# A change to a kernel

A Trainium2 kernel in raw Bass. Each change is traced through the code before it is run; then its result is given, and at the end why.

## The inputs

The reference program's inputs, by name, type and shape:

~~~text
L0_attn_a_hidden_states: float32 [8, 256, 256]
L0_attn_a_wq: float32 [256, 256]
L0_attn_a_wk: float32 [256, 256]
L0_attn_a_wv: float32 [256, 256]
L0_attn_a_wo: float32 [256, 256]
L0_attn_a_bern_u: float32 [1, 16]
L0_attn_b_wq: float32 [256, 3072]
L0_attn_b_wkv_a: float32 [256, 128]
L0_attn_b_wkv_b: float32 [64, 4096]
L0_attn_b_wo: float32 [2048, 256]
L0_attn_b_kv_norm_scale: float32 [64]
L0_ffn_W_gate: float32 [16, 256]
L0_ffn_W_qkv: float32 [768, 256]
~~~

## The kernel

This version passes the check below. Parts that the changes do not touch are left out, as marked.

~~~python
import itertools
from contextlib import ExitStack
import concourse.bass as bass
from concourse import mybir
B, T, D, H = 8, 256, 256, 16
P = 128
NT = T // P
NC = D // P
HD = D // H
NOPE, ROPE, VD, LORA = 128, 64, 128, 64
QH = NOPE + ROPE
SB, RB = T // 10, T // 2
E_TOK = T - RB
KA = SB + RB
KA_PAD = RB + 32
KA_EVEN = KA + KA % 2
G = 4
VC = 32
STK, STK_F = 96, 98
STEPS, OCT, N_PT = 12, 8, 12
# ... lines 21 to 24 left out
FLT_MAX = 3.4028234663852886e38
BIG = 1.0e4
EPS_LN, EPS_RMS = 1e-5, 1e-6
SCALE_B = QH ** -0.5
C_ID, C_MASK = 0, P
C_COS, C_SIN, C_COSK, C_SINK = 2 * P, 2 * P + T, 2 * P + 2 * T, 2 * P + 2 * T + KA_PAD
C_HM = C_SINK + KA_PAD
C_DESC = C_HM + NC * H
C_COSB = C_DESC + H
C_SINB = C_COSB + NT * ROPE
C_END = C_SINB + NT * ROPE
C_ALL = C_END + 2 * T
# ... lines 37 to 53 stand in the diff
    ALU = mybir.AluOpType
    ACT = mybir.ActivationFunctionType
# ... lines 56 to 58 left out
    with ctx:
        def sb(name, shape, dt=f32, stack=ctx):
            return stack.enter_context(nc.sbuf_tensor(name, shape, dt))
        def sem(name):
            return ctx.enter_context(nc.semaphore(name))
        x_all = sb("x_all", [P, B * NT * D])
        cst = sb("cst", [P, C_END])
# ... lines 66 to 68 left out
        big_pos = sb("big_pos", [P, 1])
        big_neg = sb("big_neg", [P, 1])
# ... lines 71 to 77 left out
        x_hi = sb("x_hi", [P, NC, TX], f32r)
        x_lo = sb("x_lo", [P, NC, TX], f32r)
        f_hi = sb("f_hi", [P, NC, F_COLS], f32r)
        f_lo = sb("f_lo", [P, NC, F_COLS], f32r)
        q_hi = sb("q_hi", [P, NC, T], f32r)
        q_lo = sb("q_lo", [P, NC, T], f32r)
        q_stack = [sb(f"q_stack{i}", [STK_F, H, T], f32r) for i in range(2)]
# ... lines 85 to 89 left out
        weights = sb("weights", [P, 12 * 3 * P])
# ... lines 91 to 93 left out
        k48 = sb("k48", [P, NT, 3 * HD], f32r)
# ... lines 95 to 97 left out
        arena = sb("arena", [P, ARENA])
        ident = cst[:, C_ID:C_ID + P]
        probs = weights[:, 0:4 * 3 * P].rearrange("p (h k) -> p h k", h=4)
        probsT = weights[:, 4 * 3 * P:].rearrange("p (h q) -> p h q", h=8)
        ps = [ctx.enter_context(nc.psum_tensor(f"bank{i}", [P, 512], f32)) for i in range(8)]
# ... lines 103 to 112 stand in the diff
        s_arena = sem("arena_initialised")
        s_split, s_fsplit = sem("a_weights_split"), sem("f_weights_split")
        s_low, s_expo = sem("a_weights_low"), sem("exponent_filled")
# ... lines 116 to 131 stand in the diff
                     qr_dve=4, qr_out=4, q_got=128, normed=2 * H, wo_ps=H // 2, scores=H, maxed=H,
                     exp=H, pT_ps=H, copied=H, oT=H // 2, o_ps=H // 2)
        def at(s, name, b, n):
            per = s["per"][name]
            return s[name], b * per + ((s["past"] + 1) * per + n)
        def wait_apart(eng, signal, value):
            eng.wait_ge(signal, value)
        def wait_since(eng, s, name, b, n):
            signal, value = at(s, name, b, n)
            if value > 0:
                eng.wait_ge(signal, value)
# ... lines 143 to 146 left out
        def halves(p):
            return p[:, :].rearrange("p (t d) -> p t d", t=2)
        scope_a, scope_b, scope_c = ExitStack(), ExitStack(), ExitStack()
        a_hi = sb("a_hi", [P, NC, A_COLS], f32r, scope_a)
        a_lo = sb("a_lo", [P, NC, A_COLS], f32r, scope_a)
        wo_a = sb("wo_a", [P, NC, D], f32, scope_a)
        ka_stack = [sb(f"ka_stack{i}", [STK_F, H, KA_PAD], f32r, scope_a) for i in range(2)]
        k_hi = sb("k_hi", [P, NC, KA_PAD], f32r, scope_a)
        k_lo = sb("k_lo", [P, NC, KA_PAD], f32r, scope_a)
        rep_hi = sb("rep_hi", [P, NC, P], f32r, scope_a)
        rep_lo = sb("rep_lo", [P, NC, P], f32r, scope_a)
# ... lines 158 to 169 left out
        def cut(*shapes):
            lo, views = 0, []
            for shape in shapes:
                n = 1
                for k in shape:
                    n *= k
                v, names = arena[:, lo:lo + n], "abcd"[:len(shape)]
                if len(shape) > 1:
                    v = v.rearrange(f"p ({' '.join(names)}) -> p {' '.join(names)}",
                                    **{k: m for k, m in zip(names[1:], shape[1:])})
                views.append(v)
                lo += n
            assert lo <= ARENA
            return views
        (nm, nm_row, rot1, rot2, krot1, krot2, q_f, k_f, psT, v_big, v_blk, e_row, e_s, q_bd, e_tok, b_row, yT, guard_t,
         guard_z, inf_m, hT, st_f) = cut(
# ... lines 186 to 192 stand in the diff
                (lo,), (2, 2 * OCT), (2, 2, P), (NT, H), (NT, 4), (NT, H), (NT, H), (NT, H), (NT, H), (NT, H), (NT, D),
                (NT, HD), (N_PT - 9, 512))
            return dict(nm=nm, nm_row=nm_row, gate_room=(lg, g_s, g_d, g_e, g_eq, g_hot, g_hotv, g_pick, kv_sh),
                        pT=pT + [pT_more[:, i, :] for i in range(N_PT - 9)])
        sa.update(nm=nm, nm_row=nm_row)
# ... lines 198 to 204 left out
        def pe_staged(c, x):
            return st_pe[:, c, W_ABS:].rearrange("p (h x f) -> p h x f", x=2, f=ROPE // 2)[:, :, x, :]\
# ... lines 207 to 212 stand in the diff
        def mm3(out_ap, lhs, rhs, stop=True):
            (lh, ll), (rh, rl) = lhs, rhs
            steps = [(l, r, c) for c in range(NC) for l, r in ((lh, rh), (lh, rl), (ll, rh))]
            for i, (l, r, c) in enumerate(steps):
                last = nc.tensor.matmul(out_ap, l(c), r(c), start=i == 0, stop=stop and i == len(steps) - 1)
            return last
# ... lines 219 to 274 left out
        def sp_put_shift(s, b, o):
            sp = nc.sync
            for i, name in enumerate(("nm_hi", "nm_lo")):
                sp.wait_ge(*at(s, name, b, o + 1))
                row = STK + i
                sp.dma_start(q_stack[b % 2][row:row + 1, o * OCT:(o + 1) * OCT, :].bitcast(f32)
                             .rearrange("o h q -> o (h q)"),
                             s["nm_row"][0:2 * OCT, i, o, :]).then_inc(s[f"shift{o}"], 16)
# ... lines 283 to 289 stand in the diff
                             part[:, :, :].bitcast(f32)).then_inc(s["q_put"], 16)
        def sp_get_q(s, b, o):
            sp = nc.sync
            sp.wait_ge(*at(s, "q_put", b, 32))
            if s is sf[0] and b < 2:
                sp.wait_ge(*at(sa, "sT_ps", B - 2 + b, (o + 1) * OCT))
            else:
                wait_since(sp, s, "sT_ps", b - 2, (o + 1) * s["per"]["sT_ps"] // 2)
# ... lines 298 to 304 stand in the diff
            act.wait_ge(*at(s, "r_ps", b, o))
            act.activation(oT[:, :, :].rearrange("p i q -> p (i q)"), ps_o[:, :], ACT.Copy).then_inc(s["oT"], 1)
# ... lines 307 to 344 left out
        def there(b):
            return 0 <= b < B
        def bank_heads(k):
            oct_, quad, part = k // 6, k % 6 // 3, k % 3
            h = oct_ * OCT + quad * 4
            return (h, 4, 0) if part == 0 else (h + 2 * (part - 1), 2, 1)
        def item_heads(stack, k):
            o, i = divmod(k, 6)
            heads = stack[:, o * OCT:(o + 1) * OCT, :]
# ... lines 354 to 361 stand in the diff
        @blk.sync
        def _(sp):
            a_cols, f_cols = a_wT.rearrange("(c p) n -> p c n", p=P), f_wT.rearrange("(c p) n -> p c n", p=P)
# ... lines 365 to 416 stand in the diff
                    sp.dma_start(out[ds(b, 1)].rearrange("o (t p) d -> p (o t) d", p=P),
                                 x_batch(b).rearrange("p (t d) -> p t d", t=NT)).then_inc(s_out, 16)
                def step(b, k):
# ... lines 420 to 473 left out
        def _(pool):
# ... lines 475 to 486 stand in the diff
            y_flat = y[:, :, :].rearrange("p t d -> p (t d)")
            zero = g.to_reg(0.0)
            def rotated(b, n):
                r1, r2, f = (rot1, rot2, q_f) if n == "q" else (krot1, krot2, k_f)
                pool.wait_ge(*at(sa, n + "_rot1", b, 1))
                pool.wait_ge(*at(sa, n + "_rot2", b, 1))
                pool.wait_ge(*at(sa, n + "_hi", b, 0))
                pool.wait_ge(*at(sa, "q_last" if n == "q" else "e_ps", b, 0))
                g.tensor_tensor(f, r1, r2, ALU.add).then_inc(sa[n + "_f"], 1)
# ... lines 496 to 502 stand in the diff
                g.tensor_tensor(x_lo[:, :, :], hT, x_hi[:, :, :].bitcast(f32), ALU.subtract).then_inc(sa["x_lo"], 1)
            def clamp(b, o):
# ... lines 505 to 514 stand in the diff
                    clamp(b, 0)
# ... lines 516 to 518 left out
                    pool_rstd(sa, b + 2)
# ... lines 520 to 534 stand in the diff
                def keys_of_f(b):
                    kv_sh = s["gate_room"][-1]
                    pool.wait_ge(*at(s, "k_sel", b, 3))
                    pool.wait_ge(*at(s, "kT_ps", b, 0))
                    g.tensor_copy(k48[:, :, 0:HD], kv_sh).then_inc(s["k48"], 1)
# ... lines 540 to 542 left out
                    g.tensor_copy(k48[:, :, 2 * HD:3 * HD], k48[:, :, 0:HD].bitcast(f32)).then_inc(s["k48"], 1)
                def causal(b, k):
                    n = 2 if k % 6 < 4 else 4
                    part = s["pT"][(STEPS * b + k) % N_PT].rearrange("p (h q) -> p h q", h=n)[:, :, 0:P]
# ... lines 547 to 597 left out
                    step_g(b, k)
# ... lines 599 to 607 stand in the diff
                wait_since(act, sa, "o_ps", b - 1, o + 1)
                if k % 2 == 0:
                    a.activation(pT[o * G + j], p2[0][:, :], ACT.Exp, scale=-1.0).then_inc(sa["exp"], 1)
                else:
                    a.activation(psT[j * VC:(j + 1) * VC, o, :], p2[1][0:VC, :], ACT.Exp, scale=-1.0)\
                        .then_inc(sa["exp"], 1)
            def high(b, n):
# ... lines 615 to 643 stand in the diff
                    act.wait_ge(*at(sa, "v_ps", b + 1, 0))
                    a.activation(rep_hi[:, :, :].rearrange("p c (g k) -> p c g k", g=G),
# ... lines 646 to 651 left out
                if k == 9 and there(b + 1):
                    act.wait_ge(*at(sa, "v_ps", b + 1, 1))
                    wait_since(act, sa, "o_ps", b - 2, 2)
                    a.activation(v_big[:, (b + 1) % 3, :, 0:HD], halves(ps_a)[:, 1, :].rearrange("p (h d) -> p h d", h=H),
# ... lines 656 to 662 stand in the diff
                    act.wait_ge(*at(sa, "wo_ps", b - 2, 0))
                    a.activation(yT, halves(ps_r), ACT.Copy).then_inc(sa["yT"], 1)
# ... lines 665 to 682 left out
            def ffn(s):
                def exp(b, k):
# ... lines 685 to 689 left out
                def step(b, k):
                    if s is sf[0] and (b, k) == (-1, 0):
                        act.wait_ge(s_dfill, N_DVE_FILLS)
# ... lines 693 to 698 stand in the diff
                    if k == 4 and there(b - 2):
# ... lines 700 to 790 left out
        def _(dve):
# ... lines 792 to 806 left out
            def fill_for_f():
# ... lines 808 to 812 left out
                v.tensor_copy(ident_bf[:, :], ident).then_inc(s_dfill, 1)
                v.tensor_copy(mask_bf[:, :], cst[:, C_MASK:C_MASK + P]).then_inc(s_dfill, 1)
                dve.wait_ge(s_dfill, N_DVE_FILLS - 3)
# ... lines 816 to 824 stand in the diff
            for i in range(3):
                v.memset(v_big[:, i], 0.0).then_inc(s_arena, 1)
                v.memset(v_blk[:, i], 0.0).then_inc(s_arena, 1)
            def guard_nan(b, t):
# ... lines 829 to 831 left out
                part = slice(t * D, (t + 1) * D)
                link(sa, "guarded", b, 2 * t + 1, v.tensor_scalar(guard_t[:, part], half, 0.0, None, ALU.max))
                v.scalar_tensor_tensor(guard_z[:, part], half, 0.0, guard_t[:, part],
                                       op0=ALU.min, op1=ALU.add).then_inc(sa["guarded"], 1)
# ... lines 836 to 847 stand in the diff
                    wait_since(dve, sa, "nm_ps", b - 1, k // OCT + 1)
                i = k % OCT * NT
                v.tensor_reduce(nm[:, k // OCT, i:i + NT],
# ... lines 851 to 864 stand in the diff
                dve.wait_ge(*at(sa, "rep", b, 0))
                link(sa, "hT", b, 1, v.tensor_scalar(h_pos[:, :, :], halves(ps_a), 0.0, BIG, ALU.max, ALU.min))
# ... lines 867 to 869 left out
                v.tensor_copy(hT[:, :, T:TX], hT[:, :, 0:TX - T]).then_inc(sa["hT"], 1)
# ... lines 871 to 916 left out
            def add_to_values(b):
                dve.wait_ge(*at(sa, "b_ps", b, 1))
                dve.wait_ge(*at(sa, "v_big", b, 1))
                into = v_big[:, b % 3, :, 0:HD]
                v.tensor_tensor(into, into, spread_bank(b).rearrange("p (h d) -> p h d", h=H),
# ... lines 922 to 941 stand in the diff
                    rotate(b + 1, "k", False)
# ... lines 943 to 945 left out
                    dve_shift_lo(sa, b - 1, 1)
# ... lines 947 to 964 stand in the diff
                    small_values(b + 1)
# ... lines 966 to 1184 left out
                for k in range(STEPS):
                    step_g(b, k)
# ... lines 1187 to 1193 stand in the diff
                    pe.wait_ge(*at(sa, f"q_got{k // OCT}", b, 48))
                    pe.wait_ge(*at(sa, f"k_got{k // OCT}", b, 48))
# ... lines 1196 to 1217 left out
            def attend_a(b, o):
                if b + 1 < B:
                    pe.wait_ge(*at(sa, "nm_lo", b + 1, o + 1))
                elif o == 0:
                    pe.wait_ge(*at(sf[0], "nm_lo", 0, 1))
# ... lines 1223 to 1235 stand in the diff
                last.then_inc(sa["o_ps"], 1)
            def untranspose_a(b, o):
# ... lines 1238 to 1251 left out
            def project_y(b, t):
# ... lines 1253 to 1255 left out
                if b == B - 1:
                    pe.wait_ge(*at(sf[0], "nm_lo", 1, 1))
                for c in range(NC):
# ... lines 1259 to 1285 stand in the diff
                pe.wait_ge(*at(sa, "q_last", b, 2))
                for c in range(NC):
                    last = mm(ps_b[0:H, 0:KA_PAD], q_bd[:, c, :], k_f[:, c, :], start=c == 0, stop=c == NC - 1)
                last.then_inc(sa["e_ps"], 1)
# ... lines 1290 to 1296 stand in the diff
            def keep_busy(n):
                for _ in range(n):
                    mm(p2[1][:, 0:T], ident, cst[:, 0:T], start=True, stop=True)
            def step_a(b, k):
# ... lines 1301 to 1307 stand in the diff
                if (b, k) == (1, 0):
                    pe.wait_ge(s_shift, 4)
                if there(b):
                    scores_a(b, k)
# ... lines 1312 to 1318 stand in the diff
                    untranspose_a(b - 2, 0)
                if k == 1 and there(b - 1):
                    turn_maxima_a(b - 1, 1)
                if k == 3 and there(b - 2):
# ... lines 1323 to 1329 stand in the diff
                if k == 8 and there(b + 1):
# ... lines 1331 to 1350 left out
            def ffn(s):
# ... lines 1352 to 1420 left out
                def prepare_f(b, k):
# ... lines 1422 to 1430 left out
                    elif k == 10:
                        pe.wait_ge(*at(s, "k48", b, 3))
                        for t in range(NT):
                            last = transpose(ps_b[0:3 * HD, t * P:(t + 1) * P], k48[:, t, :].bitcast(f32), ident)
# ... lines 1435 to 1441 stand in the diff
                    if s is sf[0] and (b, k) == (1, 0):
                        pe.wait_ge(*at(sa, "exp", B - 1, H))
# ... lines 1444 to 1600 left out
def constants():
# ... lines 1602 to 1604 left out
    c[:, C_ID:C_ID + P] = np.eye(P, dtype=f)
    c[:, C_MASK:C_MASK + P] = np.where(np.arange(P)[None, :] > np.arange(P)[:, None], f(-1e30), f(0))
# ... lines 1607 to 1614 stand in the diff
                      (C_COSK, np.cos(ang[:, keys]) * k_scale), (C_SINK, np.sin(ang[:, keys]) * sign * k_scale)):
# ... lines 1616 to 1622 stand in the diff
    cos, sin = np.cos(ang), np.sin(ang)
    c[:, C_COSB:C_COSB + NT * ROPE] = np.concatenate([cos, cos], 2).reshape(P, -1)
    c[:, C_SINB:C_SINB + NT * ROPE] = np.concatenate([-sin, sin], 2).reshape(P, -1)
    ang = np.tile((pos[None, :] * inv[:, None]).astype(f), (4, 1))
# ... lines 1627 to 1638 left out
    turned = (np.arange(D) // HD) * HD + (np.arange(D) % HD + HD // 2) % HD
# ... lines 1640 to 1643 left out
    consts, consts16 = constants()
# ... lines 1645 to 1668 left out
~~~

## The check

Each version is built for the chip and then run in the instruction-level simulator with its race detector on. The run must end, and the outputs must be finite and agree with the reference within bounds. A version can fail by a data race, a semaphore race, a deadlock, NaN or inf, wrong values, a read of memory that it has not written, or a refusal by the build. The simulator fills memory that was never written with NaN and refuses most reads of bytes that still belong to an earlier tile.

## Change 1, to the kernel above

~~~diff
--- before.py
+++ after.py
@@ -37,17 +37,17 @@
 F_V, F_K, F_G = D, 2 * D, 3 * D
 F_COLS = 3 * D + H
 TX = T + KA_PAD - RB
-A_COLS = 5 * D
+A_COLS = 3 * D
+A_K, A_V = D, 2 * D
 W_KVA = NOPE
 W_ABS = LORA + ROPE
 W_PE = W_ABS + H * LORA
 W_COLS = W_PE + H * ROPE
 ROPE_SLOTS = {4: 0, 5: 1, 6: 2, 7: 3}
 ABS_SLOTS = {9: 0, 10: 1, 11: 2, 12: 3}
-PROJECTED = {0: ("k", False, 1), 1: ("k", True, 0), 2: ("k", True, 1), 4: ("q", False, 0), 5: ("q", False, 1),
-             6: ("q", True, 0), 7: ("q", True, 1)}
-BUSY = {(-1, 12): 4, (-1, 14): 4, (0, 0): 8, (1, 0): 4}
-GUARD_STEPS = {2: (0, 0), 3: (0, 1), 6: (0, 2), 8: (0, 3), 11: (0, G), 12: (1, 0), 14: (1, 1), 15: (1, 2)}
+PROJECTED = {0: ("k", 1), 1: ("q", 0), 2: ("q", 1)}
+BUSY = {(-2, 11): 6, (-2, 15): 8, (-1, 8): 6, (-1, 10): 4, (-1, 12): 6, (-1, 14): 6, (0, 0): 8, (1, 0): 8}
+GUARD_STEPS = {2: (0, 0), 3: (0, 1), 6: (0, 2), 8: (0, 3), 12: (1, 0), 14: (1, 1), 15: (1, 2)}
 def hybrid_layers_kernel(nc, x_in, a_wT, a_woT, a_u, f_wT, b_wqn, b_wqp, b_wkT, b_wvT, b_wo, b_wkva,
                          b_norm, consts, consts16, out):
     f32, f32r, bf16, i32 = mybir.dt.float32, mybir.dt.float32r, mybir.dt.bfloat16, mybir.dt.int32
@@ -103,10 +103,10 @@
         ps_s, ps_t, ps_o, ps_a, ps_b = ps[0:3], ps[3:5], ps[5], ps[6], ps[7]
         p1, p2, ps_r = ps[0:2], ps[2:4], ps[4]
         scr_q = [nc.dram_tensor(f"scr_q{i}", [D, T], f32, kind="Internal").ap() for i in range(2)]
-        scr_k = [nc.dram_tensor(f"scr_k{i}", [D, KA_PAD], f32, kind="Internal").ap() for i in range(2)]
-        s_const = sem("constants_loaded")
+        s_const, s_rope = sem("constants_loaded"), sem("rotation_tables_loaded")
         s_x0, s_x = sem("first_x_loaded"), sem("x_loaded")
-        s_wk, s_wq, s_wf, s_id = sem("a_keys_loaded"), sem("a_queries_values_loaded"), sem("f_loaded"), sem("identity_loaded")
+        s_wk, s_wq, s_wv = sem("a_keys_loaded"), sem("a_queries_loaded"), sem("a_values_loaded")
+        s_wf, s_id = sem("f_loaded"), sem("identity_loaded")
         s_w = sem("small_weights_loaded")
         s_fill, s_shift = sem("stack_fills_done"), sem("shift_rows_filled")
         s_dfill = sem("dve_fills_done")
@@ -116,16 +116,16 @@
         s_stage = sem("attn_b_weights_staged")
         s_out = sem("out_stored")
         b_rope, b_prep, b_hi, b_lo, b_mvo, b_mask = sem("b_rope"), sem("b_prep"), sem("b_hi"), sem("b_lo"), sem("b_mvo"), sem("b_mask")
-        TURNED = dict(q_hi=1, q_lo=1, q_put=32, q_got0=48, q_got1=48, nm_ps=2, nm_hi=2, nm_lo=2, shift0=32, shift1=32,
+        TURNED = dict(q_hi=1, q_lo=1, q_got0=48, q_got1=48, nm_ps=2, nm_hi=2, nm_lo=2, shift0=32, shift1=32,
                       o_ps=2, oT=2, r_ps=2, y=6)
         def signals(layer, kind, **own):
             per = dict(stats=4, rstd=2, xn=1, xT=1, x_hi=1, x_lo=1, x_done=1, **own)
             return dict(kind=kind, per=per, past=0, **{n: sem(f"{layer}_{n}") for n in per})
-        sa = signals("attn_a", "a", **TURNED, hT=3, q_ps=1, qr_ps=1, q_rot1=1, q_rot2=1, q_f=1, k_ps=1, kr_ps=1,
-                     k_rot1=1, k_rot2=1, k_f=1, k_hi=1, k_lo=1, k_put=32, k_got0=48, k_got1=48, q_last=2, tok_ps=1, e_tok=1, e_ps=1,
+        sa = signals("attn_a", "a", **TURNED, hT=3, q_ps=1, q_swap=1, q_rot1=1, q_rot2=1, q_f=1, k_ps=1, k_swap=1,
+                     k_rot1=1, k_rot2=1, k_f=1, k_hi=1, k_lo=1, k_got0=48, k_got1=48, q_last=2, tok_ps=1, e_tok=1, e_ps=1,
                      e_dve=11, e_exp=3, v_ps=1, v_big=1, v_small=1, b_ps=1, v_done=1, rep=2, s_ps=H, maxed=H,
-                     clamped=2, sT_ps=H, exp=H, guard=10, yT_ps=1, yT=1, wo_ps=NT, guarded=8)
-        sf = [signals("ffn", "f", **TURNED, q_ps=1, kg_ps=2, k_sel=3, k48=3, kT_ps=1, k_stack=1, v_ps=1, v_sel=2,
+                     clamped=2, sT_ps=H, exp=H, guard=8, guard_first=2, yT_ps=1, yT=1, wo_ps=NT, guarded=7)
+        sf = [signals("ffn", "f", **TURNED, q_put=32, q_ps=1, kg_ps=2, k_sel=3, k48=3, kT_ps=1, k_stack=1, v_ps=1, v_sel=2,
                       gate=11, gate_exp=1, s_ps=STEPS, maxed=STEPS, sT_ps=STEPS, exp=STEPS, causal=STEPS)]
         sf.append({**sf[0], "past": B})
         sm = signals("attn_b", "b", kva_ps=1, kva=3, rms=2, k_tok=2, k_odd=1, kT_ps=1, kT=1, qa_ps=4, qa_out=4, qr_ps=4,
@@ -186,7 +186,7 @@
             (2, 2 * OCT), (2, 2, P), (NC, T), (NC, T), (NC, KA_PAD), (NC, KA_PAD), (NC, T), (NC, KA_PAD), (2, 512),
             (3, H, VC), (3, G, G * VC), (KA,), (16,), (NC, H), (D,), (D,), (NC, T), (NT * D,), (NT * D,), (NT * D,),
             (NC, TX), (NC, F_COLS))
-        st_a, = cut((NC, A_COLS))
+        st_a = weights[:, 0:NC * A_COLS].rearrange("p (c n) -> p c n", c=NC)
         pT = [weights[:, i * 512:(i + 1) * 512] for i in range(9)]
         def room(lo):
             _, nm, nm_row, lg, g_s, g_d, g_e, g_eq, g_hot, g_hotv, g_pick, kv_sh, pT_more = cut(
@@ -207,6 +207,11 @@
                 .rearrange("p (g j) f -> p g j f", j=4)
         def pe_columns(w, c, x):
             return w[:, c, W_PE:W_COLS].rearrange("p (g x j f) -> p x g j f", x=2, j=4, f=ROPE // 2)[:, x]
+        def by_head(w, c, n):
+            v = w[:, c, n * D:(n + 1) * D]
+            return v.rearrange("p (g j d) -> p g d j", g=NC, d=HD)
+        def by_feature(w, c, n):
+            return w[:, c, n * D:(n + 1) * D].rearrange("p (g d j) -> p g d j", g=NC, d=HD)
         X, AW, FW, WB = (x_hi, x_lo), (a_hi, a_lo), (f_hi, f_lo), (wb_hi, wb_lo)
         def cols(pair, lo, n):
             return tuple((lambda c, w=w: w[:, c, lo:lo + n]) for w in pair)
@@ -283,7 +288,7 @@
         def sp_put_q(s, b):
             sp = nc.sync
             for o in range(2):
-                sp.wait_ge(*(at(sa, f"q_got{o}", B - 1, 48) if s is sf[0] and b == 0 else at(s, f"q_got{o}", b, 0)))
+                sp.wait_ge(*at(s, f"q_got{o}", b, 0))
             for part, scratch, name in ((q_hi, scr_q[0], "q_hi"), (q_lo, scr_q[1], "q_lo")):
                 sp.wait_ge(*at(s, name, b, 1))
                 sp.dma_start(scratch.rearrange("(c p) t -> p c t", p=P),
@@ -298,7 +303,16 @@
             part = slice(o * OCT, (o + 1) * OCT)
             for row, hl in enumerate((0, 0, 1)):
                 sp.dma_start(q_stack[b % 2][row * HD:(row + 1) * HD, part, :].bitcast(f32),
-                             scr_q[hl].rearrange("(h d) t -> d h t", d=HD)[:, part, :]).then_inc(s[f"q_got{o}"], 16)
+                             scr_q[hl].rearrange("(c d h) t -> d c h t", d=HD, h=OCT)[:, o])\
+                    .then_inc(s[f"q_got{o}"], 16)
+        def sp_stack(b, n, o):
+            sp = nc.sync
+            sp.wait_ge(*at(sa, n + "_lo", b, 1))
+            wait_since(sp, sa, "sT_ps", b - 2, (o + 1) * OCT)
+            stack, n_t, rows = (q_stack, T, (q_hi, q_hi, q_lo)) if n == "q" else (ka_stack, KA, (k_hi, k_lo, k_hi))
+            for row, part in enumerate(rows):
+                sp.dma_start(stack[b % 2][row * HD:(row + 1) * HD, o * OCT:(o + 1) * OCT, 0:n_t].bitcast(f32),
+                             part[:, o, 0:n_t].bitcast(f32)).then_inc(sa[f"{n}_got{o}"], 16)
         def act_out_T(s, b, o):
             act = nc.scalar
             act.wait_ge(*at(s, "o_ps", b, o + 1))
@@ -354,8 +368,8 @@
             if i < 4:
                 return heads.rearrange("p (g j) q -> p g j q", g=2)[:, :, i, :]
             return heads.rearrange("p (g i j) q -> p j g i q", g=2, i=2)[:, :, :, i - 4, P:T]
-        def begin(eng, s):
-            for name, n in s["per"].items():
+        def begin(eng, s, lo=0, step=1):
+            for name, n in list(s["per"].items())[lo::step]:
                 if n:
                     eng.sem_inc(s[name], n)
         blk = ctx.enter_context(nc.Block())
@@ -365,52 +379,35 @@
             sp.dma_start(x_all[:, 0:NT * D].rearrange("p (t d) -> p t d", t=NT),
                          x_in[0].rearrange("(t p) d -> p t d", p=P)).then_inc(s_x0, 16)
             sp.dma_start(cst[:, 0:C_COS], consts[:, 0:C_COS]).then_inc(s_id, 16)
-            sp.dma_start(st_a[:, :, 2 * D:4 * D], a_cols[:, :, 2 * D:4 * D]).then_inc(s_wk, 16)
-            sp.dma_start(cst[:, C_COS:C_END], consts[:, C_COS:C_END]).then_inc(s_const, 16)
-            sp.dma_start(st_a[:, :, 0:2 * D], a_cols[:, :, 0:2 * D]).then_inc(s_wq, 16)
-            sp.dma_start(st_a[:, :, 4 * D:5 * D], a_cols[:, :, 4 * D:5 * D]).then_inc(s_wq, 16)
+            sp.dma_start(st_a[:, :, A_K:A_V], a_cols[:, :, 2 * D:3 * D]).then_inc(s_wk, 16)
+            sp.dma_start(st_a[:, :, 0:A_K], a_cols[:, :, 0:D]).then_inc(s_wq, 16)
+            sp.dma_start(cst[:, C_COS:C_COSB], consts[:, C_COS:C_COSB]).then_inc(s_rope, 16)
+            sp.dma_start(st_a[:, :, A_V:A_COLS], a_cols[:, :, 4 * D:5 * D]).then_inc(s_wv, 16)
             sp.dma_start(cst16[:, 0:D + P], consts16).then_inc(s_const, 16)
             sp.dma_start(cst16[:, D + P:D + P + 1], a_u).then_inc(s_const, 16)
+            sp.dma_start(cst[:, C_COSB:C_END], consts[:, C_COSB:C_END]).then_inc(s_const, 16)
             for b in range(1, B):
                 sp.dma_start(x_all[:, b * NT * D:(b + 1) * NT * D].rearrange("p (t d) -> p t d", t=NT),
                              x_in[b].rearrange("(t p) d -> p t d", p=P)).then_inc(s_x, 16)
             sp.dma_start(wo_a[:, :, :], a_woT.rearrange("(c p) n -> p c n", p=P)).then_inc(s_w, 16)
             sp.dma_start(st_f, f_cols).then_inc(s_wf, 16)
             sp.dma_start(norm_bc[:, :], b_norm.partition_broadcast(P)).then_inc(s_w, 16)
+            begin(sp, sf[0])
             begin(sp, sm)
-            def put_k(b):
-                for o in range(2):
-                    sp.wait_ge(*at(sa, f"k_got{o}", b, 0))
-                for part, scratch, name in ((k_hi, scr_k[0], "k_hi"), (k_lo, scr_k[1], "k_lo")):
-                    sp.wait_ge(*at(sa, name, b, 1))
-                    sp.dma_start(scratch.rearrange("(c p) t -> p c t", p=P),
-                                 part[:, :, :].bitcast(f32)).then_inc(sa["k_put"], 16)
-            def get_k(b, o):
-                sp.wait_ge(*at(sa, "k_put", b, 32))
-                wait_since(sp, sa, "sT_ps", b - 2, (o + 1) * OCT)
-                part = slice(o * OCT, (o + 1) * OCT)
-                for row, hl in enumerate((0, 1, 0)):
-                    sp.dma_start(ka_stack[b % 2][row * HD:(row + 1) * HD, part, 0:KA].bitcast(f32),
-                                 scr_k[hl].rearrange("(h d) t -> d h t", d=HD)[:, part, 0:KA])\
-                        .then_inc(sa[f"k_got{o}"], 16)
             def step_a(b, k):
                 if (b, k) in ((-1, 8), (0, 8)):
                     sp.wait_ge(s_fill, 2 if b < 0 else 4)
                 if k == 0 and there(b):
-                    sp_get_q(sa, b, 1)
-                    get_k(b, 1)
+                    sp_stack(b, "q", 1)
+                    sp_stack(b, "k", 1)
                 if k == 3 and there(b - 1):
                     sp_put_shift(sa, b - 1, 1)
-                if k == 6 and there(b + 1):
-                    put_k(b + 1)
                 if k == 8 and there(b + 1):
-                    get_k(b + 1, 0)
+                    sp_stack(b + 1, "k", 0)
+                if k == 10 and there(b + 1):
+                    sp_stack(b + 1, "q", 0)
                 if k == 11 and there(b):
                     sp_put_shift(sa, b, 0)
-                if k == 11 and there(b + 1):
-                    sp_put_q(sa, b + 1)
-                if k == 12 and there(b + 1):
-                    sp_get_q(sa, b + 1, 0)
             def ffn(s, last_layer):
                 def store(b):
                     sp.wait_ge(*at(s, "x_done", b, 1))
@@ -475,12 +472,15 @@
             g = nc.gpsimd
             g.memset(expo[:, :], -0.5).then_inc(s_expo, 1)
             pool.wait_ge(s_expo, 1)
-            for stack in ka_stack:
-                g.memset(stack[STK:STK_F, :, :].bitcast(f32), -1.0).then_inc(s_shift, 1)
-            pool.wait_ge(s_shift, 2)
-            for stack in ka_stack:
-                g.memset(stack[STK:STK_F, :, KA:KA_PAD].bitcast(f32), 0.0).then_inc(s_shift, 1)
-            pool.wait_ge(s_shift, 4)
+            def fill(stack):
+                g.memset(stack[0:STK, :, :].bitcast(f32), 0.0).then_inc(s_fill, 1)
+            def fill_shifts():
+                for stack in ka_stack:
+                    g.memset(stack[STK:STK_F, :, :].bitcast(f32), -1.0).then_inc(s_shift, 1)
+                pool.wait_ge(s_shift, 2)
+                for stack in ka_stack:
+                    g.memset(stack[STK:STK_F, :, KA:KA_PAD].bitcast(f32), 0.0).then_inc(s_shift, 1)
+                pool.wait_ge(s_shift, 4)
             def residual(s, b, src, ready):
                 pool.wait_ge(*ready)
                 g.tensor_tensor(x_batch(b), x_batch(b), src, ALU.add).then_inc(s["x_done"], 1)
@@ -496,7 +496,8 @@
             def low(b, n):
                 f, hi, lo = (q_f, q_hi, q_lo) if n == "q" else (k_f, k_hi, k_lo)
                 pool.wait_ge(*at(sa, n + "_hi", b, 1))
-                pool.wait_ge(*at(sa, n + "_put", b, 0))
+                for o in range(2):
+                    pool.wait_ge(*at(sa, f"{n}_got{o}", b, 0))
                 g.tensor_tensor(lo[:, :, :], f, hi[:, :, :].bitcast(f32), ALU.subtract).then_inc(sa[n + "_lo"], 1)
             def x_lo_a(b):
                 pool.wait_ge(*at(sa, "x_hi", b, 1))
@@ -505,10 +506,20 @@
                 pool.wait_ge(*at(sa, "maxed", b, (o + 1) * OCT))
                 g.tensor_scalar(nm[:, o, :], nm[:, o, :], CLAMP, -CLAMP, ALU.min, ALU.max).then_inc(sa["clamped"], 1)
             def guard(b, o, j):
-                pool.wait_ge(*at(sa, "exp", b, o * OCT + (2 * j + 1 if j < G else OCT)))
-                p = pT[o * G + j] if j < G else psT[:, o, :]
+                pool.wait_ge(*at(sa, "exp", b, o * OCT + 2 * j + 1))
+                p = pT[o * G + j]
                 g.tensor_scalar(p, p, 0.0, None, ALU.max).then_inc(sa["guard"], 1)
             def step_a(b, k):
+                if (b, k) == (-2, 4):
+                    fill(q_stack[0])
+                if (b, k) == (-2, 6):
+                    fill(ka_stack[0])
+                    fill(q_stack[1])
+                if (b, k) == (-1, 14):
+                    fill(ka_stack[1])
+                    pool.wait_ge(s_fill, 4)
+                    pool.wait_ge(*at(sa, "x_lo", 1, 1))
+                    fill_shifts()
                 if k == 0 and there(b - 1):
                     clamp(b - 1, 1)
                 if k == 8 and there(b):
@@ -520,15 +531,15 @@
                 if k == 6 and there(b + 1):
                     low(b + 1, "k")
                 if k == 7 and there(b - 3):
-                    residual(sa, b - 3, guard_z, at(sa, "guarded", b - 3, 8))
+                    residual(sa, b - 3, guard_t, at(sa, "guarded", b - 3, 7))
+                if k == 7 and there(b + 1):
+                    rotated(b + 1, "q")
                 if k == 9 and there(b + 1):
-                    rotated(b + 1, "q")
-                if k == 10 and there(b + 1):
                     low(b + 1, "q")
-                if k == 13 and there(b + 2):
+                if k == 13 and b > -2 and there(b + 2):
                     x_lo_a(b + 2)
-                if k < 2 and there(b - 2):
-                    guard(b - 2, 1, G - 1 + k)
+                if k == 0 and there(b - 2):
+                    guard(b - 2, 1, G - 1)
                 if k in GUARD_STEPS and there(b - 1):
                     guard(b - 1, *GUARD_STEPS[k])
             def ffn(s):
@@ -599,9 +610,15 @@
         @blk.scalar
         def _(act):
             a = nc.scalar
-            begin(act, sf[0])
+            begin(act, sa, 1, 2)
+            def split_turned(hi, staged, n, signal):
+                for c in range(NC):
+                    last = a.activation(by_feature(hi, c, n), by_head(staged, c, n), ACT.Copy)
+                last.then_inc(signal, 1)
             act.wait_ge(s_wk, 16)
-            a.activation(a_hi[:, :, 2 * D:4 * D], st_a[:, :, 2 * D:4 * D], ACT.Copy).then_inc(s_split, 1)
+            split_turned(a_hi, st_a, 1, s_split)
+            act.wait_ge(s_wq, 16)
+            split_turned(a_hi, st_a, 0, s_split)
             def exp_a(b, k):
                 o, j = k // OCT, k % OCT // 2
                 act.wait_ge(*at(sa, "sT_ps", b, k + 1))
@@ -615,29 +632,27 @@
                 f, hi = (q_f, q_hi) if n == "q" else (k_f, k_hi)
                 act.wait_ge(*at(sa, n + "_f", b, 1))
                 act.wait_ge(*at(sa, n + "_lo", b, 0))
-                act.wait_ge(*at(sa, n + "_put", b, 0))
+                for o in range(2):
+                    act.wait_ge(*at(sa, f"{n}_got{o}", b, 0))
                 a.activation(hi[:, :, :], f, ACT.Copy).then_inc(sa[n + "_hi"], 1)
-            def fill(stack):
-                rows = stack[0:STK, :, :].rearrange("p h t -> p (h t)").rearrange("p (n k) -> p n k", k=P)
-                a.activation(rows, ident[0:STK].unsqueeze(1).to_broadcast([STK, rows.shape[1], P]), ACT.Copy,
-                             scale=0.0).then_inc(s_fill, 1)
+            def swap(b, n):
+                n_t, r, bank = (T, rot2, ps_b) if n == "q" else (KA_PAD, krot2, ps_a)
+                act.wait_ge(*at(sa, n + "_rot1", b, 1))
+                for into, of in ((slice(0, P // 2), slice(P // 2, P)), (slice(P // 2, P), slice(0, P // 2))):
+                    last = a.activation(r[into], halves(bank)[of, :, 0:n_t], ACT.Copy)
+                last.then_inc(sa[n + "_swap"], 1)
             def step_a(b, k):
-                if (b, k) == (-2, 0):
-                    act.wait_ge(s_id, 16)
-                    fill(q_stack[0])
-                if (b, k) == (-2, 15):
-                    fill(ka_stack[0])
-                if (b, k) == (-1, 6):
-                    fill(q_stack[1])
-                if (b, k) == (0, 1):
-                    fill(ka_stack[1])
-                if (b, k) == (-2, 14):
-                    act.wait_ge(s_wq, 32)
-                    for lo, hi in ((0, 2 * D), (4 * D, 5 * D)):
-                        a.activation(a_hi[:, :, lo:hi], st_a[:, :, lo:hi], ACT.Copy).then_inc(s_split, 1)
+                if (b, k) == (-1, 2):
+                    act.wait_ge(s_wv, 16)
+                    a.activation(a_hi[:, :, A_V:A_COLS], st_a[:, :, A_V:A_COLS], ACT.Copy).then_inc(s_split, 1)
+                if k == 2 and there(b + 1):
+                    swap(b + 1, "k")
+                if k == 5 and there(b + 1):
+                    swap(b + 1, "q")
                 if (b, k) == (2, 3):
                     act.wait_ge(s_wf, 16)
-                    a.activation(f_hi[:, :, :], st_f, ACT.Copy).then_inc(s_fsplit, 1)
+                    split_turned(f_hi, st_f, 0, s_fsplit)
+                    a.activation(f_hi[:, :, D:F_COLS], st_f[:, :, D:F_COLS], ACT.Copy).then_inc(s_fsplit, 1)
                 if k == 2 and there(b - 1):
                     act_shift_hi(sa, b - 1, 1)
                 if k == 2 and there(b + 1):
@@ -656,7 +671,7 @@
                                  ACT.Copy).then_inc(sa["v_big"], 1)
                 if k == 10 and there(b):
                     act_shift_hi(sa, b, 0)
-                if k == 10 and there(b + 1):
+                if k == 8 and there(b + 1):
                     high(b + 1, "q")
                 if k == 10 and there(b - 2):
                     act.wait_ge(*at(sa, "yT_ps", b - 2, 1))
@@ -693,6 +708,9 @@
                     if k == 3 and there(b + 1):
                         act.wait_ge(*at(s, "q_ps", b + 1, 1))
                         act.wait_ge(*at(s, "q_put", b + 1, 0))
+                        if s is sf[0] and b + 1 == 0:
+                            for o in range(2):
+                                act.wait_ge(*at(sa, f"q_got{o}", B - 1, 48))
                         a.activation(q_hi[:, :, :], halves(ps_b), ACT.Copy).then_inc(s["q_hi"], 1)
                     if k == 3 and there(b - 1):
                         act_shift_hi(s, b - 1, 1)
@@ -816,9 +834,17 @@
                 for m in v_sh:
                     v.memset(m[:, :, HD:HD + 1], 1.0).then_inc(s_dfill, 1)
                 dve.wait_ge(s_dfill, N_DVE_FILLS)
-            def split_a(lo, hi, n):
-                dve.wait_ge(s_split, n)
-                v.tensor_tensor(a_lo[:, :, lo:hi], st_a[:, :, lo:hi], a_hi[:, :, lo:hi].bitcast(f32),
+            def split_turned(lo, staged, hi, n, signal):
+                for c in range(NC):
+                    last = v.tensor_tensor(by_feature(lo, c, n), by_head(staged, c, n),
+                                           by_feature(hi, c, n).bitcast(f32), ALU.subtract)
+                last.then_inc(signal, 1)
+            def split_a(n):
+                dve.wait_ge(s_split, 2 - n)
+                split_turned(a_lo, st_a, a_hi, n, s_low)
+            def split_values():
+                dve.wait_ge(s_split, 3)
+                v.tensor_tensor(a_lo[:, :, A_V:A_COLS], st_a[:, :, A_V:A_COLS], a_hi[:, :, A_V:A_COLS].bitcast(f32),
                                 ALU.subtract).then_inc(s_low, 1)
             v.memset(big_pos[:, :], BIG)
             v.memset(big_neg[:, :], -BIG)
@@ -836,12 +862,16 @@
             def guard_inf(b, i):
                 m = inf_m.bitcast(i32)
                 wait_apart(dve, *at(sa, "guarded", b, 4 + i))
-                if i % 2 == 0:
-                    ins = v.tensor_scalar(m, guard_z, (FLT_MAX, -FLT_MAX)[i // 2], None,
-                                          (ALU.is_gt, ALU.is_lt)[i // 2])
+                if i == 0:
+                    ins = v.tensor_scalar(m, guard_z, 0.0, 0.0, ALU.mult, ALU.is_equal)
+                elif i == 1:
+                    ins = v.tensor_scalar(guard_t, guard_z, -BIG, BIG, ALU.max, ALU.min)
                 else:
-                    ins = v.copy_predicated(guard_z, m, (big_pos, big_neg)[i // 2][:, :].to_broadcast([P, NT * D]))
+                    ins = v.copy_predicated(guard_t, m, guard_z)
                 ins.then_inc(sa["guarded"], 1)
+            def guard_first(b, o):
+                dve.wait_ge(*at(sa, "exp", b, (o + 1) * OCT))
+                v.tensor_scalar(psT[:, o, :], psT[:, o, :], 0.0, None, ALU.max).then_inc(sa["guard_first"], 1)
             def maximum_a(b, k):
                 dve.wait_ge(*at(sa, "s_ps", b, k + 1))
                 if k % OCT == 0:
@@ -851,14 +881,16 @@
                                 p1[k % 2][:, 0:NT * KA_PAD].rearrange("p (t k) -> p t k", t=NT)[:, :, 0:KA], AX.X,
                                 ALU.min).then_inc(sa["maxed"], 1)
             def rotate(b, n, second):
-                n_t = KA_PAD if n == "k" else T
-                r, bank = ((krot1, krot2) if n == "k" else (rot1, rot2))[second], (ps_a, ps_b)[second]
+                n_t, r1, r2, bank = (T, rot1, rot2, ps_b) if n == "q" else (KA_PAD, krot1, krot2, ps_a)
                 table = ((C_COSK, C_SINK) if n == "k" else (C_COS, C_SIN))[second]
-                dve.wait_ge(*at(sa, n + ("_ps", "r_ps")[second], b, 1))
-                dve.wait_ge(*at(sa, n + "_f", b, 0))
-                v.tensor_tensor(r, halves(bank)[:, :, 0:n_t],
-                                cst[:, table:table + n_t].unsqueeze(1).to_broadcast([P, NC, n_t]),
-                                ALU.mult).then_inc(sa[n + ("_rot1", "_rot2")[second]], 1)
+                table = cst[:, table:table + n_t].unsqueeze(1).to_broadcast([P, NC, n_t])
+                if second:
+                    dve.wait_ge(*at(sa, n + "_swap", b, 1))
+                    v.tensor_tensor(r2, r2, table, ALU.mult).then_inc(sa[n + "_rot2"], 1)
+                else:
+                    dve.wait_ge(*at(sa, n + "_ps", b, 1))
+                    dve.wait_ge(*at(sa, n + "_f", b, 0))
+                    v.tensor_tensor(r1, halves(bank)[:, :, 0:n_t], table, ALU.mult).then_inc(sa[n + "_rot1"], 1)
             def turn_x(b):
                 dve.wait_ge(*at(sa, "xT", b, 1))
                 dve.wait_ge(*at(sa, "x_lo", b, 0))
@@ -922,20 +954,24 @@
                                 ALU.add).then_inc(sa["v_done"], 1)
             def step_a(b, k):
                 if (b, k) == (-2, 9):
-                    split_a(2 * D, 4 * D, 1)
+                    split_a(1)
                 if (b, k) == (-2, 14):
+                    dve.wait_ge(*at(sa, "x_hi", 0, 1))
+                    v.tensor_tensor(x_lo[:, :, :], hT, x_hi[:, :, :].bitcast(f32), ALU.subtract).then_inc(sa["x_lo"], 1)
+                    split_a(0)
+                if (b, k) == (-1, 5):
+                    split_values()
                     fill_values()
-                if (b, k) == (-2, 15):
-                    split_a(0, 2 * D, 2)
-                    split_a(4 * D, 5 * D, 3)
+                    dve.wait_ge(s_const, 48)
                 if (b, k) == (2, 4):
-                    dve.wait_ge(s_fsplit, 1)
-                    v.tensor_tensor(f_lo[:, :, :], st_f, f_hi[:, :, :].bitcast(f32), ALU.subtract).then_inc(s_fsplit, 1)
+                    dve.wait_ge(s_fsplit, 2)
+                    split_turned(f_lo, st_f, f_hi, 0, s_fsplit)
+                    v.tensor_tensor(f_lo[:, :, D:F_COLS], st_f[:, :, D:F_COLS], f_hi[:, :, D:F_COLS].bitcast(f32),
+                                    ALU.subtract).then_inc(s_fsplit, 1)
                 if (b, k) == (3, 4):
                     fill_for_f()
                 if (b, k) == (-1, 1):
-                    dve.wait_ge(s_low, 3)
-                    dve.wait_ge(s_const, 48)
+                    dve.wait_ge(s_rope, 16)
                 if k in (0, 2) and there(b):
                     last_row(b, k == 2)
                 if k == 1 and there(b + 1):
@@ -947,18 +983,22 @@
                 if k == 3 and there(b + 1):
                     rotate(b + 1, "k", True)
                     repeat_lo(b + 1)
+                if k == 2 and there(b - 2):
+                    guard_first(b - 2, 1)
+                if k == 9 and there(b - 1):
+                    guard_first(b - 1, 0)
                 if k == 4 and there(b + 2):
                     dve_stats(sa, b + 2)
-                if k == (5 if b < B - 1 else 7) and there(b):
+                if k == 7 and there(b):
                     add_to_values(b)
+                if k == 4 and there(b + 1):
+                    rotate(b + 1, "q", False)
                 if k == 6 and there(b + 1):
-                    rotate(b + 1, "q", False)
-                if k in (5, 6) and there(b - 3):
-                    guard_inf(b - 3, k - 3)
+                    rotate(b + 1, "q", True)
+                if k == 5 and there(b - 3):
+                    guard_inf(b - 3, 2)
                 if k == 7 and there(b - 2):
                     dve_quotients(sa, b - 2, 1)
-                if k == 8 and there(b + 1):
-                    rotate(b + 1, "q", True)
                 if k == 8 and there(b + 2):
                     dve_normalize(sa, b + 2)
                 if k == 9 and there(b + 1):
@@ -1187,7 +1227,7 @@
         @blk.tensor
         def _(pe):
             mm, transpose = nc.tensor.matmul, nc.tensor.transpose
-            begin(pe, sa)
+            begin(pe, sa, 0, 2)
             pe.wait_ge(s_id, 16)
             def scores_a(b, k):
                 if k % OCT == 0:
@@ -1223,13 +1263,13 @@
                 if o == 0:
                     pe.wait_ge(*at(sa, "v_done", b, 1))
                     pe.wait_ge(*at(sa, "v_small", b, 1))
-                pe.wait_ge(*at(sa, "guard", b, 5 * o + G))
+                pe.wait_ge(*at(sa, "guard", b, G * (o + 1)))
                 for i in range(2):
                     for j in range(G):
                         mm(ps_o[j * VC:(j + 1) * VC, i * T:(i + 1) * T], v_big[:, b % 3, o * OCT + i * G + j, :],
                            pT[o * G + j][:, i * T:(i + 1) * T], start=i == 0, stop=False, skip_group_check=True)
             def attend_small(b, o):
-                pe.wait_ge(*at(sa, "guard", b, 5 * o + 5))
+                pe.wait_ge(*at(sa, "guard_first", b, o + 1))
                 for i in range(2):
                     last = mm(ps_o[:, i * T:(i + 1) * T], v_blk[:, b % 3, 2 * o + i, :], psT[:, o, i * T:(i + 1) * T],
                               start=False, stop=True, skip_group_check=True)
@@ -1259,27 +1299,26 @@
                     last = mm(halves(ps_r)[:, t, :], yT[:, c, t * P:(t + 1) * P], wo_a[:, c, :], start=c == 0,
                               stop=c == NC - 1)
                 last.then_inc(sa["wo_ps"], 1)
-            def project_a(b, n, turned, c):
+            def project_a(b, n, c):
                 if c == 0 and n == "k":
-                    pe.wait_ge(*(at(sa, "e_dve", b - 1, 1) if turned else at(sa, "x_lo", b, 1)))
+                    pe.wait_ge(*at(sa, "x_lo", b, 1))
                 elif c == 0:
-                    pe.wait_ge(*at(sa, "k_rot2" if turned else "k_rot1", b, 1))
-                    if turned:
-                        pe.wait_ge(*at(sa, "v_done", b, 0))
-                bank, w = (ps_a, ps_b)[turned], 2 * (n == "k") + turned
+                    pe.wait_ge(*at(sa, "e_dve", b - 1, 1))
+                    wait_since(pe, sa, "v_done", b, -1)
+                bank, w = (ps_a, A_K) if n == "k" else (ps_b, 0)
                 lo, n_t = (T - RB, KA_PAD) if n == "k" else (0, T)
-                last = mm3(halves(bank)[:, c, 0:n_t], cols(AW, w * D + c * P, P), cols(X, lo, n_t))
+                last = mm3(halves(bank)[:, c, 0:n_t], cols(AW, w + c * P, P), cols(X, lo, n_t))
                 if c == NC - 1:
-                    last.then_inc(sa[n + ("r_ps" if turned else "_ps")], 1)
+                    last.then_inc(sa[n + "_ps"], 1)
             def values_a(b):
-                pe.wait_ge(*at(sa, "q_rot1", b, 1))
+                pe.wait_ge(*at(sa, "k_swap", b, 1))
                 pe.wait_ge(*at(sa, "rep", b, 2))
-                mm3(ps_a[:, 0:D], cols((rep_hi, rep_lo), 0, P), cols(AW, 4 * D, D))
-                mm3(ps_a[:, D:2 * D], cols(X, P, P), cols(AW, 4 * D, D)).then_inc(sa["v_ps"], 1)
+                mm3(ps_a[:, 0:D], cols((rep_hi, rep_lo), 0, P), cols(AW, A_V, D))
+                mm3(ps_a[:, D:2 * D], cols(X, P, P), cols(AW, A_V, D)).then_inc(sa["v_ps"], 1)
             def last_token(b):
-                pe.wait_ge(*at(sa, "q_rot2", b, 1))
+                pe.wait_ge(*at(sa, "q_swap", b, 1))
                 tok = tuple((lambda c, w=w: w[:, c, E_TOK:E_TOK + 1].to_broadcast([P, P])) for w in X)
-                mm3(ps_b[:, T:2 * T], tok, cols(AW, 4 * D, D)).then_inc(sa["tok_ps"], 1)
+                mm3(ps_b[:, T:2 * T], tok, cols(AW, A_V, D)).then_inc(sa["tok_ps"], 1)
             def last_row(b):
                 pe.wait_ge(*at(sa, "e_tok", b, 1))
                 pe.wait_ge(*at(sa, "k_f", b, 1))
@@ -1290,7 +1329,7 @@
             def spread_row(b):
                 pe.wait_ge(*at(sa, "e_dve", b, 11))
                 if there(b + 1):
-                    pe.wait_ge(*at(sa, "k_rot2", b + 1, 1))
+                    pe.wait_ge(*at(sa, "q_swap", b + 1, 1))
                 else:
                     pe.wait_ge(*at(sa, "oT", b - 2, 2))
                 mm(spread_bank(b), cst16[:, D:D + P], b_row[0:H, :], start=True, stop=True).then_inc(sa["b_ps"], 1)
@@ -1301,7 +1340,9 @@
                 keep_busy(BUSY.get((b, k), 0))
                 if (b, k) == (-2, 15):
                     pe.wait_ge(s_low, 1)
-                if (b, k) == (-1, 4):
+                if (b, k) == (-1, 1):
+                    pe.wait_ge(s_low, 2)
+                if (b, k) == (-1, 8):
                     pe.wait_ge(s_low, 3)
                 if (b, k) == (-1, 13):
                     pe.wait_ge(s_const, 48)
@@ -1312,7 +1353,7 @@
                 if there(b - 1):
                     scores_aT(b - 1, k)
                 if k == 15 and there(b + 2):
-                    project_a(b + 2, "k", False, 0)
+                    project_a(b + 2, "k", 0)
                 if k in PROJECTED and there(b + 1):
                     project_a(b + 1, *PROJECTED[k])
                 if k == 0 and there(b - 2):
@@ -1323,7 +1364,7 @@
                     attend_a(b - 2, 1)
                 if k == 4 and there(b - 2):
                     attend_small(b - 2, 1)
-                if k == (4 if b < B - 1 else 6) and there(b):
+                if k == 6 and there(b):
                     spread_row(b)
                 if k == 6 and there(b - 2):
                     untranspose_a(b - 2, 1)
@@ -1435,7 +1476,7 @@
                         last.then_inc(s["kT_ps"], 1)
                 def step(b, k):
                     if s is sf[0] and (b, k) == (-1, 0):
-                        pe.wait_ge(s_fsplit, 2)
+                        pe.wait_ge(s_fsplit, 4)
                         pe.wait_ge(s_dfill, N_DVE_FILLS)
                     if s is sf[0] and (b, k) == (0, 0):
                         pe.wait_ge(*at(sa, "maxed", B - 1, H))
@@ -1607,8 +1648,8 @@
     pos = np.arange(T, dtype=f)
     inv = (f(1.0) / f(10000.0) ** (np.arange(0, HD, 2, dtype=f) / f(HD))).astype(f)
     ang = pos[None, :] * inv[:, None]
-    ang = np.tile(np.concatenate([ang, ang]), (P // HD, 1)).astype(f)
-    sign = np.tile(np.repeat(np.array([-1, 1], f), HD // 2), P // HD)[:, None]
+    ang = np.repeat(np.concatenate([ang, ang]), P // HD, 0).astype(f)
+    sign = np.repeat(np.array([-1, 1], f), P // 2)[:, None]
     k_scale = f(-(HD ** -0.5))
     keys = np.concatenate([np.arange(T - RB, T), np.arange(KA_PAD - RB)])
     for lo, table in ((C_COS, np.cos(ang)), (C_SIN, np.sin(ang) * sign),
@@ -1616,7 +1657,7 @@
         c[:, lo:lo + table.shape[1]] = table
     for t in range(NC):
         for p in range(P):
-            c[p, C_HM + t * H + (t * P + p) // HD] = 1
+            c[p, C_HM + t * H + t * OCT + p % OCT] = 1
     c[:, C_DESC:C_DESC + H] = H - np.arange(H, dtype=f)
     inv = (f(1.0) / f(10000.0) ** (np.arange(0, ROPE, 2, dtype=f) / f(ROPE))).astype(f)
     ang = (pos[:, None] * inv[None, :]).astype(f).reshape(NT, P, ROPE // 2).transpose(1, 0, 2)
~~~

### Trace

1. Hunks in order.
- Constants: `A_COLS` 1280 to 768, new `A_K`, `A_V`, `PROJECTED`, `BUSY`, `GUARD_STEPS`.
- Semaphores and DRAM scratch: `scr_k`, `k_put`, sa's `q_put`, `qr_ps`, `kr_ps` go; `q_swap`, `k_swap`, `guard_first`, `s_rope`, `s_wv` come; `guard` 8, `guarded` 7.
- `st_a` moves from `arena` to `weights`. Helpers `by_head`, `by_feature` are added.
- SP: `sp_put_q` waits, a `(c d h)` view in `sp_get_q`, new `sp_stack`, new load order. `begin` is split over PE, ACT and SP.
- Pool: stack fills, late shift fills, guards, residual from `guard_t`.
- ACT: `split_turned`, `swap`, earlier `high`. DVE: splits, `x_lo(0)`, `guard_inf`, `guard_first`, `rotate`.
- PE: `project_a`, `values_a`, `last_token`, `spread_row` at 6. Host: angles, signs, head mask.

2. Layout. `by_head` reads column g*128+j*16+d, and `by_feature` writes g*128+d*8+j. A projected partition is therefore d*8+j. `sp_stack` sends `part[:, o, 0:n_t]`, 128 rows in that order, into `[16, 8, n_t]`: d outer, head inner. Element counts are 128*256 on both sides for q and 128*153 for k. A source and destination of different shape already occur in `sp_put_shift` (`[1, 2048]` from 16 rows of 128). Dim 0 alone steps partitions on both SBUF sides. Row triples stay (hi, hi, lo) and (hi, lo, hi).

3. Does the rotation agree? Features 0 to 7 are partitions 0 to 63, so exchanging halves of 64 is the turn by HD/2. `np.repeat(..., 8, 0)` gives angle row d at d*8+j, and the sign is -1 on 64 rows, then +1. The head mask is `t * OCT + p % OCT`, which matches. The columns loaded, 0:D, 2D:3D and 4D:5D, are plain q, k, v.

4. f queries. `split_turned(f_hi, st_f, 0, ...)` turns the same columns, `scr_q` receives rows (c d h), and the read `"(c d h) t -> d c h t"[:, o]` gives `[16, 8, T]`. `s_fsplit` goes 1, 2 on ACT, then 3, 4 on DVE; PE waits 4. Any waiter in left-out lines is not visible.

5. Weight order. ACT raises `s_split` 1 (k), 2 (q), 3 (v). `split_a(1)` waits 1, `split_a(0)` waits 2, `split_values` 3. PE waits `s_low` 1 at (-2,15) before k, 2 at (-1,1) before q at k=1, 3 at (-1,8) before values. `st_a` takes 1536 of 4608 columns in `weights`. The first `pT` write is `exp_a(0, 0)`, behind `sT_ps`, which PE raises after its wait on `s_low` 3. No overlap in time.

6. Are `v_big` fills ordered before ACT's write at (-1,9)? `s_low` 3 is raised before `fill_values`, so the chain through `v_ps` does not cover them. Another does: ACT's `high(0, "q")` at k=8 waits `q_f`, Pool's `rotated` waits `q_rot2`, and DVE raises that at (-1,6), after the fills at (-1,5) in its strict FIFO. `act.wait_ge(*at(sa, n + "_f", b, 1))` closes it.

7. `rot2` is written by ACT, then in place by DVE. `swap` waits `n_rot1(b, 1)`, and `rot1` waits `n_f(b, 0)`, so the previous Pool read is over. `rotate(..., True)` waits `n_swap`. DVE and ACT do not read the bank together, because of the `rot1` wait. ACT may read PSUM and write SBUF; starts at 0 and 64 are quadrant starts.

8. `ps_a`: `values_a` waits `k_swap`, which follows `k_rot1`. `ps_b`: q's first part waits `e_dve(b-1, 1)` and `wait_since(..., "v_done", b, -1)`. For step b=-1 the second value is 0 and is skipped; for step b=0 it is 1, for step 3 it is 4, begin plus batches 0 to 2. The spread read of two batches before q's batch is over; the same step's spread comes later, at k=6, behind `q_swap(b+1)`.

9. Can `last_token(b+1)` overwrite `ps_b` while `add_to_values(b)` reads it? Formerly the turned q projection waited for `v_done`; now `last_token` waits only `q_swap`. The read is in DVE step 7. The call of `last_token` and the body of `scores_a` are left out. Its old condition was `q_rot2`, raised in DVE step 8, which suggests a call at k=9 or later. If `scores_a` waits for the alternating `p1` bank, then from k=10 it would need the maximum of DVE step 8, after the read. The printed lines do not settle this; it remains the largest residual risk.

10. `sp_stack` buffers: it waits `n_lo(b, 1)`, and `low` waited `n_hi`. Reuse is held by `high` and `low` on both `got` signals at (b, 0), 48 per batch and full counts. Stack reuse waits `sT_ps(b-2, (o+1)*8)`; at SP step 8 with o=0 PE has passed score 7 of that batch. At step 0 of b with o=1, all 16 are done. No cycle.

11. Fills. Pool raises `s_fill` for q0, ka0, q1, then ka1. SP waits 2 at (-1,8) and 4 at (0,8), before slot 1 is written. `fill_shifts` waits x_lo(1), raised by Pool itself at (-1,13). PE's `s_shift` 4 at (1,0) is the printed guard for the shift rows.

12. x_lo(0) moves to DVE at (-2,14) behind `x_hi`, and Pool skips b=-2, so there is one increment.

13. Guards. Pool does j=0..3 at 2, 3, 6, 8, then 12, 14, 15 and 0: eight in order. PE waits 4 and 8. `guard_first(b-1, 0)` at 9 waits exp 8; `guard_first(b-2, 1)` at 2 waits 16, before `attend_small` at 4. Rewriting `psT` waits `o_ps`.

14. Infinity: `z*0 == 0` is 1 only for finite z; `guard_t` is the clamp to 1e4 and gets z back where finite. Counts are 4+3=7. Is `guard_t` rewritten under Pool's residual? In `guard_nan` no wait is printed between the `guard_t` and `guard_z` writes, so the wait that protected `guard_z` must stand before both. That covers `guard_t`.

15. Starts. `begin` slices 0::2 and 1::2 cover every sa signal once. Waits of the form (0, n) with n above 0 need the begin amount as well. sf's first q write waits sa's `q_got` at 48, which covers `q_hi` and, through it, `q_lo`. `s_rope` precedes the rotation and `C_HM`; `s_const` totals 48, and only 48 is awaited in print.

16. No certain fault was found. The riskiest new access is ACT's `swap` with the `ps_b` traffic after it. `act.wait_ge(*at(sa, n + "_rot1", b, 1))` and `pe.wait_ge(*at(sa, "q_swap", b, 1))` close its own part. Step 9 leaves a possible bank race whose deciding lines are not printed. The forecast is a pass, with a data race as the main alternative.

Verdict before the run: it passes the check (chance of passing: 73 in 100).

### Result

The version passed the check. It also gave the right result on a Trainium2 chip.

## Why change 1 passed

A near version failed with a data race:

~~~text
RaceCondition: Single-core race (core 0)
READ(arena) without proper synchronization with prior op WRITE(arena) which is DVE instruction #30, but this READ is only synchronized with DVE instructions through #27.
Prior Instruction I-4943 : DVE TensorTensor wait:S[attn_a_q_f]>=1 out=[dt.float32@arena_set+544:[[12544, 128], [1, 512]]] in=[dt.float32@bank7_set:[[512, 128], [1, 512]], dt.float32@cst_set+256:[[1392, 128], [0, 2], [1, 256]]] op=AluOpType.mult  update:S[attn_a_q_rot1]++1
[cut]
~~~

From that version to this one:

~~~diff
--- before.py
+++ after.py
@@ -187,5 +187,5 @@
             (3, H, VC), (3, G, G * VC), (KA,), (16,), (NC, H), (D,), (D,), (NC, T), (NT * D,), (NT * D,), (NT * D,),
             (NC, TX), (NC, F_COLS))
-        st_a, = cut((NC, A_COLS))
+        st_a = weights[:, 0:NC * A_COLS].rearrange("p (c n) -> p c n", c=NC)
         pT = [weights[:, i * 512:(i + 1) * 512] for i in range(9)]
         def room(lo):
@@ -518,4 +518,6 @@
                 if (b, k) == (-1, 14):
                     fill(ka_stack[1])
+                    pool.wait_ge(s_fill, 4)
+                    pool.wait_ge(*at(sa, "x_lo", 1, 1))
                     fill_shifts()
                 if k == 0 and there(b - 1):
~~~

The easiest place to break was the staging buffer of the value weights. The change splits those weights late: ACT reads `st_a[:, :, A_V:A_COLS]` at (-1,2) and DVE in `split_values()` at (-1,5). DVE has already issued `rotate(b + 1, "q", False)` at (-1,4).

In the near version `st_a, = cut((NC, A_COLS))` put the staging at arena columns 0 to 1535, with the values at 512-767 and 1280-1535. `rot1` starts at 32 + 512 = 544 and ends at 1055; `rot2` takes 1056-1567. The message's write at `arena_set+544`, 512 wide, raising `attn_a_q_rot1`, is exactly that rotation. The reader is not named. It is not ACT's copy of the values: ACT issues that before `swap(0, "k")`, and DVE waits for `k_swap` at (-1,3), before this write. That leaves `split_values`, which reads 544-767 on DVE after the overwrite.

`st_a = weights[:, 0:NC * A_COLS]` removes the overlap. There the next printed writer is `exp_a(0, 0)`, behind PE's `pe.wait_ge(s_low, 3)`. The original was safe in the arena because all splits stood at or before (-2,15), with `dve.wait_ge(s_low, 3)` at (-1,1).

The deciding rule comes from the code's offsets: staged bytes need their last read before the aliased write. The added Pool waits do not touch this pair.

The trace in hindsight. The forecast was right. Step 5 decided it: it places `st_a` in `weights` and shows its reads finished before the first `pT` write. It did not compute the arena overlap with `rot1` that made the move necessary, and step 16 ranked `swap` as the riskiest access instead. 

Step 9 rested on left-out lines, the `last_token` call and the body of `scores_a`. Step 14 inferred a wait before the `guard_t` write from left-out lines. The passing run settles both doubts for the simulator: no race was found. The chip run gave the right result, which does not prove those orders on every schedule. The near version on a chip: not run.

To carry over. When a split of staged weights is moved later, list the views that share the staging columns and compare each one's first write with the last staged read, including writes on the same engine.
